# A change to a kernel

A Trainium2 kernel in raw Bass. Each change is traced through the code before it is run; then its result is given, and at the end why.

## The inputs

The reference program's inputs, by name, type and shape:

~~~text
L0_attn_x: float32 [8, 1024, 256]
L0_attn_Wq: float32 [16, 256, 16]
L0_attn_Wk: float32 [16, 256, 16]
L0_attn_Wv: float32 [16, 256, 16]
L0_ffn_Wg: float32 [256, 1024]
L0_ffn_bg: float32 [1024]
L0_ffn_Wu: float32 [256, 1024]
L0_ffn_bu: float32 [1024]
L0_ffn_Wd: float32 [1024, 256]
L0_ffn_bd: float32 [256]
L0_ffn_Wq: float32 [256, 512]
L0_ffn_keys: float32 [4, 64, 2, 64]
L0_ffn_down_embed: float32 [1024, 256]
L0_ffn_up_embed: float32 [1024, 256]
L1_attn_wq: float32 [128, 256]
L1_attn_wk: float32 [128, 256]
L1_attn_wv: float32 [128, 256]
L1_attn_wo: float32 [256, 128]
L1_ffn_Wm: float32 [256, 256]
L1_ffn_bm: float32 [256]
L1_ffn_expert_emb: float32 [32, 16]
L1_ffn_W1: float32 [16, 32, 128]
L1_ffn_b1: float32 [16, 128]
L1_ffn_W2: float32 [16, 128, 32]
L1_ffn_b2: float32 [16, 32]
L1_ffn_Wo: float32 [256, 256]
L1_ffn_bo: float32 [256]
~~~

## The kernel

This version passes the check below. Parts that the changes do not touch are left out, as marked.

~~~python
from contextlib import ExitStack
import numpy as np
import concourse.bass as bass
from concourse import mybir
F32 = mybir.dt.float32
BF16 = mybir.dt.bfloat16
F32R = mybir.dt.float32r
ALU = mybir.AluOpType
ACT = mybir.ActivationFunctionType
AX = mybir.AxisListType
P = 128
D = 256
DC = D // P
T = 1024
KT = T // P
BANK = 512
EPS = 1e-5
FAR = -1e30
def wait(engine, sem, value):
    if not isinstance(value, int) or value > 0:
        engine.wait_ge(sem, value)
# ... lines 22 to 42 left out
def ln_scales(nc, STATS, MEAN, RS, tag, loads=None, consts=None):
    with ExitStack() as ctx:
# ... lines 45 to 47 left out
        with nc.Block() as block:
# ... lines 49 to 57 left out
            def _(dve):
# ... lines 59 to 66 left out
                nc.vector.scalar_tensor_tensor(out=VE, in0=DM, scalar=0.25, in1=VE,
                                               op0=ALU.mult, op1=ALU.add).then_inc(var_ready, 1)
# ... lines 69 to 83 left out
def causal_attention(nc, x, X, STATS, MEAN, RS, B, Wq, Wk, Wv, ident, identb):
    H, HS = Wq.shape[0], Wq.shape[2]
    HH = H // 2
    G = 4
    PARTS_Q = (0, 0, 1, 1, 0, 2)
    PARTS_K = (0, 1, 0, 1, 2, 0)
    K6 = len(PARTS_Q) * HS
    K9 = K6 + 3
    SCALE = 1.0 / float(np.sqrt(D))
    MAXU = sorted(((h, n, qt, kc) for qt in range(KT) for kc in range(qt // 4 + 1)
                   for n in (min(2, BANK // min(BANK, (qt + 1) * P - kc * BANK)),) for h in range(0, G, n)),
                  key=lambda u: (u[0] + u[1], u))
    SCORES = [(g, kt, j, c) for g in range(2) for kt in range(KT) for j in range(G) for c in range(kt // 4, 2)]
    def back_pieces():
        out = []
# ... lines 99 to 113 stand in the diff
            head = VALUES + (projections(third_hf) if third_hf is not None else [])
# ... lines 115 to 122 stand in the diff
                    done += columns[at]
                    at += 1
                after[min(at, len(BACK) - 1)].append(u)
                spent += c
        after[OUT_AT].append(("o", 0))
        after[-1].append(("o", 1))
        return after
    NPT = 8
    with ExitStack() as ctx:
        def sb(name, shape, dt=F32):
            return ctx.enter_context(nc.sbuf_tensor(name, shape, dt))
        def sem(name):
            return ctx.enter_context(nc.semaphore(name))
        wq = sb("wq_sb", [P, DC, H, HS])
        wk = sb("wk_sb", [P, DC, H, HS])
        wv = sb("wv_sb", [P, DC, H, HS])
        maskq = sb("mask_query_major", [P, P], BF16)
        maskk = sb("mask_key_major", [P, P], BF16)
        XT = sb("xnT", [P, DC, T])
        V = sb("values", [P, 2, KT, HH, 32])
        QS = sb("q_stack", [P, 2, HH, T], BF16)
        KS = sb("k_stack", [P, 2, HH, T], BF16)
        PT = sb("probsT", [P, NPT, T])
        REM = sb("split_rest", [P, BANK])
        PC = sb("split_parts", [P, 2, 3, BANK], BF16)
        M2 = sb("maxima", [P, HH, KT, 2])
        NM = sb("row_max", [P, 2, G * KT])
# ... lines 150 to 152 left out
        RZ = sb("recip_sum", [P, 4, G])
        XN = OS[:, 0:2 * D].rearrange("p (s d) -> p s d", s=2)
        ON = REM[:, 0:4 * G * HS].rearrange("p (t j d) -> p t j d", t=4, j=G)
        F = [ctx.enter_context(nc.psum_tensor(f"front{i}", [P, BANK], F32)) for i in range(3)]
        ST = [ctx.enter_context(nc.psum_tensor(f"scoresT{i}", [P, BANK], F32)) for i in range(3)]
        PV = ctx.enter_context(nc.psum_tensor("pv", [P, 2 * BANK], F32))
# ... lines 159 to 161 left out
        consts_ready = sem("consts_ready")
# ... lines 163 to 191 left out
        def consts(pool):
            nc.gpsimd.memset(maskq[:, :], 0.0).then_inc(masks_zeroed, 1)
            nc.gpsimd.memset(maskk[:, :], 0.0).then_inc(masks_zeroed, 1)
            nc.gpsimd.memset(V[:, :, :, :, HS:32], 0.0).then_inc(masks_zeroed, 1)
            pool.wait_ge(masks_zeroed, 3)
            nc.gpsimd.memset(KS[K6:K9, :, :, :], 1.0).then_inc(consts_ready, 1)
            pool.wait_ge(consts_ready, 1)
            nc.gpsimd.affine_select(out=maskq[:, :], in_=maskq[:, :], compare_op=ALU.is_ge, fill=FAR,
                                    base=0, pattern=[[-1, P]], channel_multiplier=1).then_inc(consts_ready, 1)
            nc.gpsimd.affine_select(out=maskk[:, :], in_=maskk[:, :], compare_op=ALU.is_ge, fill=FAR,
                                    base=0, pattern=[[1, P]], channel_multiplier=-1).then_inc(consts_ready, 1)
            nc.gpsimd.memset(V[:, :, :, :, HS:HS + 1], 1.0).then_inc(consts_ready, 1)
# ... lines 204 to 249 left out
        def _(pe):
            pe.sem_inc(pv_done, 2)
            pe.wait_ge(weights_in, 16 * 3 * DC)
            pe.wait_ge(consts_ready, 4)
            def fill(unit, base, k, b, hf):
# ... lines 255 to 260 left out
                elif unit == ("p", 0) and hf == 0:
                    pe.wait_ge(front_free, AHEAD + base + k + 3)
# ... lines 263 to 266 left out
                pe.wait_ge(front_free, AHEAD + base + k + 1)
# ... lines 268 to 298 left out
            def turn_out(b, base, k, hf, g):
                pe.wait_ge(out_ready, 4 * b + 2 * hf + g + 2)
                for c in range(2):
                    pe.wait_ge(front_free, AHEAD + base + k + 1)
# ... lines 303 to 308 left out
            def scores(b, hf, g, kt, j):
                h = G * g + j
                if kt == 0 and j == 0:
                    pe.wait_ge(maxrows_in[g], 16 * (2 * b + hf + 1))
                for c in range(kt // 4, 2):
                    i = SCORES.index((g, kt, j, c)) + hf * len(SCORES)
                    pe.wait_ge(probs_ready, SPB * b + i + 1)
                    bank = ST[i % 3]
                    q0 = max(kt * P, c * BANK)
                    at = q0 - c * BANK
                    diag = c == kt // 4
                    mm = nc.tensor.matmul(bank[:, at:BANK], KS[0:K9, hf, h, kt * P:(kt + 1) * P],
                                          QS[0:K9, hf, h, q0:(c + 1) * BANK], start=True, stop=not diag)
# ... lines 322 to 338 stand in the diff
                    if piece[0] == "s":
                        scores(b, hf, *piece[1:])
                    else:
                        values(b, hf, *piece[1:])
                    for unit in after:
                        k = fill(unit, base, k, *((b, hf) if unit[0] == "o" else third if unit[0] in "xp" else following))
                return k
            k0 = 0
            for unit in projections(0) + VALUES:
                k0 = fill(unit, 0, k0, 0, 0)
            for unit in projections(1):
                k0 = fill(unit, 0, k0, 0, 1)
            for unit in MAXIMA:
                k0 = fill(unit, 0, k0, 0, 0)
            if B > 1:
                with pe.Fori(0, B - 1) as b:
# ... lines 355 to 360 left out
        def _(act):
            act.sem_inc(probs_ready, 3)
            act.sem_inc(out_ready, 1)
            with act.Fori(0, B) as b:
                for i, (g, kt, j, c) in enumerate(SCORES + SCORES):
# ... lines 366 to 370 left out
                    q0 = max(kt * P, c * BANK)
# ... lines 372 to 377 left out
                    nc.scalar.activation(OS[:, :], PV[:, :], ACT.Copy).then_inc(out_ready, 1)
        @block.vector
        def _(dve):
            dve.sem_inc(front_free, AHEAD + 3)
            dve.sem_inc(outs_added, 1)
            nc.vector.memset(M2[:, :, :, :], -3e38)
            def norm(b, t):
                nc.vector.tensor_scalar(XN[:, t % 2, :], X[:, KT * b + t, :], MEAN[:, bass.ds(KT * b + t, 1)],
                                        RS[:, bass.ds(KT * b + t, 1)], ALU.subtract, ALU.mult).then_inc(xn_ready, 1)
            def empty(unit, base, k, b, hf):
# ... lines 388 to 397 left out
                dve.wait_ge(front_done, base + k + 1)
# ... lines 399 to 407 left out
                elif kind == "p":
                    u = unit[1]
                    pc = PC[:, u % 2, :, :]
                    wait(dve, parts_stored[u % 2], 16 * (2 * n + u // 2))
                    nc.vector.tensor_copy(pc[:, 0, :], bank[:, :])
                    dve.drain()
                    nc.vector.tensor_tensor(REM[:, :], bank[:, :], pc[:, 0, :], ALU.subtract).then_inc(front_free, 1)
# ... lines 415 to 417 left out
                    nc.vector.tensor_tensor(pc[:, 2, :], REM[:, :], pc[:, 1, :], ALU.subtract).then_inc(parts_ready, 1)
                elif kind == "m":
# ... lines 420 to 422 left out
                    nc.vector.tensor_reduce(M2[:, hs, qt, kc], bank[:, 0:heads * w].rearrange("p (h k) -> p h k", h=heads),
                                            AX.X, ALU.max).then_inc(front_free, 1)
# ... lines 425 to 429 left out
                elif kind == "t":
                    wait(dve, maxp_stored, 16 * (2 * n + unit[1]))
# ... lines 432 to 434 left out
                    nc.vector.scalar_tensor_tensor(out=MREM[:, :], in0=turned, scalar=-1.0, in1=MP[:, 0, :],
                                                   op0=ALU.mult, op1=ALU.subtract).then_inc(front_free, 1)
# ... lines 437 to 439 left out
                    nc.vector.tensor_tensor(MP[:, 2, :], MREM[:, :], MP[:, 1, :], ALU.subtract).then_inc(maxp_ready, 1)
                return k + 1
            def add_out(b, base, k, hf, g):
                for c in range(2):
                    dve.wait_ge(front_done, base + k + 1)
# ... lines 445 to 447 left out
                    nc.vector.tensor_tensor(ON, o[:, :, :, 0:HS], RZ[:, :, :].unsqueeze(3).to_broadcast([P, 4, G, HS]),
                                            ALU.mult).then_inc(front_free, 1)
# ... lines 450 to 452 left out
                    add = nc.vector.tensor_tensor(xs, xs, ON.rearrange("p t j d -> p t (j d)"), ALU.add)
                    k += 1
                add.then_inc(outs_added, 1)
# ... lines 456 to 478 left out
def expert_weights(nc, WQ, KY, DN, loaded, MT, DT, WQT, KB, ident):
    NK, _, H, KD = KY.shape
    NB = DN.shape[1]
    with ExitStack() as ctx:
# ... lines 483 to 485 left out
        zeroed = ctx.enter_context(nc.semaphore("prep_zeroed"))
        PAIRS = [(p, r) for p in range(2) for r in range(H // 2)]
        with nc.Block() as block:
            @block.tensor
            def _(pe):
                pe.wait_ge(loaded, 16 * (DC + 3))
                n = 0
                for s, r in PAIRS:
                    wait(pe, copied, n - 1)
# ... lines 495 to 499 left out
                for s, r in PAIRS:
                    wait(pe, copied, n - 1)
# ... lines 502 to 505 left out
                for c in range(DC):
                    wait(pe, copied, n)
# ... lines 508 to 512 left out
                for b in range(NB):
                    wait(pe, copied, n - 1)
# ... lines 515 to 542 left out
def expert_ffn(nc, X, STATS, MEAN, RS, B, Wg, bg, Wu, bu, Wd, bd, Wq, keys, down, up, ident):
    H, NK, _, KD = keys.shape
    NE = down.shape[0]
# ... lines 546 to 549 left out
    TT = 4
    TM = TT * P
    NM = B * KT // TT
    TOPK = 8
    with ExitStack() as ctx:
        def sb(name, shape, dt=F32):
            return ctx.enter_context(nc.sbuf_tensor(name, shape, dt))
        def sem(name):
            return ctx.enter_context(nc.semaphore(name))
# ... lines 559 to 571 left out
        E = sb("pair_exp", [P, 2, NE])
        S = sb("expert_weight", [P, TT, NE])
        SD = sb("silu_down", [P, NB, TM])
        GS = sb("silu_gate", [P, 2, TM])
# ... lines 576 to 582 left out
        RZ = sb("recip_z", [P, H])
# ... lines 584 to 592 left out
        def loads(sp):
# ... lines 594 to 599 left out
            for dst, src in moves:
                sp.dma_start(dst, src).then_inc(weights_in, 16)
# ... lines 602 to 613 left out
        F = [ctx.enter_context(nc.psum_tensor(f"front0_{i}", [P, BANK], F32)) for i in range(2)]
# ... lines 615 to 724 left out
        def _(pool):
            pool.wait_ge(weights_in, ALL_IN)
            with pool.Fori(0, NM) as m:
                pool.wait_ge(xn_ready, TT * (m + 1))
                xs = X[:, bass.ds(TT * m, TT), :]
                nc.gpsimd.tensor_tensor(xs, xs, bdr[:, :].unsqueeze(1).to_broadcast([P, TT, D]), ALU.add).then_inc(biased, 1)
                for t in range(TT):
                    pool.wait_ge(front_free, 2 * TT * m + TT + t + 3)
                    for h in range(H):
                        pool.wait_ge(a_free, H * TT * m + H * t + h + 1)
                        nc.gpsimd.tensor_tensor(A[:, h, :].rearrange("p (i j) -> p i j", i=NR),
                                                SM[:, t, 0, h, 0:NR].unsqueeze(2).to_broadcast([P, NR, NK]),
                                                SM[:, t, 1, h, :].unsqueeze(1).to_broadcast([P, NR, NK]),
                                                ALU.add).then_inc(a_ready, 1)
        @block.scalar
        def _(act):
            act.wait_ge(weights_in, ALL_IN)
            act.sem_inc(front_free, 2)
            act.sem_inc(dg_free, 2)
# ... lines 744 to 789 left out
        def _(dve):
            dve.wait_ge(weights_in, ALL_IN)
            dve.sem_inc(h_done, 2)
            dve.sem_inc(a_free, H)
            dve.sem_inc(e_free, 2)
            dve.sem_inc(w_ready, 1)
            dve.sem_inc(out_free, 2)
# ... lines 797 to 801 left out
            def tops(m, t):
                dve.wait_ge(front_free, 2 * TT * m + TT + t + 3)
                dve.sem_inc(tiles_begun, 1)
# ... lines 805 to 818 left out
                dve.sem_inc(t8_ready, 1)
# ... lines 820 to 825 left out
            def choose(m, t, h):
                top = T8[:, t % 2, :, :]
                dve.wait_ge(e_ready, H * (TT * m + t) + h + 1)
                nc.vector.scalar_tensor_tensor(out=E[:, h % 2, :], in0=A[:, h, :], scalar=top[:, h, TOPK - 1:TOPK],
                                               in1=E[:, h % 2, :], op0=ALU.is_ge, op1=ALU.mult).then_inc(a_free, 1)
                dve.drain()
                if h == 0:
                    nc.vector.tensor_scalar(S[:, t, :], E[:, 0, :], RZ[:, 0:1], None, ALU.mult).then_inc(e_free, 1)
# ... lines 834 to 843 left out
                nc.vector.tensor_tensor(S[:, t, NE - 1:NE], S[:, t, NE - 1:NE], SUM[:, :], ALU.add).then_inc(s_ready, 1)
            def hidden(m, f):
                dve.wait_ge(u_done, FB * m + f + 1)
                dve.wait_ge(dg_free, (NB + FB) * m + NB + f + 3)
                nc.vector.scalar_tensor_tensor(out=HT[:, f, :], in0=UB[f % 2][:, :], scalar=buc[:, f:f + 1],
                                               in1=GS[:, f % 2, :], op0=ALU.add, op1=ALU.mult).then_inc(h_done, 1)
            def weigh(m, t):
                tok = slice(t * P, (t + 1) * P)
                dve.wait_ge(st_done, TT * m + t + 1)
                nc.vector.tensor_tensor(SD[:, :, tok], SP[:, :, :], SD[:, :, tok], ALU.mult).then_inc(w_ready, 1)
            def add(m, t):
# ... lines 855 to 905 left out
def rotary_attention(nc, X, STATS, MEAN, RS, B, Wq, Wk, Wv, Wo, cos_d, sin_d, ident):
    HD = Wq.shape[0]
# ... lines 908 to 913 left out
    with ExitStack() as ctx:
        def sb(name, shape, dt=F32):
            return ctx.enter_context(nc.sbuf_tensor(name, shape, dt))
        def sem(name):
            return ctx.enter_context(nc.semaphore(name))
        RAW = sb("w_raw", [P, 4, D])
        WT = sb("w_turned", [P, 5, DC, HD])
        WOT = sb("woT", [HD, D])
# ... lines 922 to 929 left out
        V = sb("values1", [P, 2, KT, HD])
        PQ = sb("probs", [P, 2, T])
        PT = sb("probsT1", [P, 2, KT, P])
# ... lines 933 to 936 left out
        RZ = sb("recip_sum1", [P, 4])
        F = [ctx.enter_context(nc.psum_tensor(f"front1_{i}", [P, BANK], F32)) for i in range(2)]
        SC = ctx.enter_context(nc.psum_tensor("scores1", [P, T], F32))
        TP = ctx.enter_context(nc.psum_tensor("turned1", [P, KT, P], F32))
        OP = ctx.enter_context(nc.psum_tensor("pv1", [P, BANK], F32))
# ... lines 942 to 956 left out
        def loads(sp):
            for i, w in enumerate((Wq, Wk, Wv)):
                sp.dma_start(RAW[0:HD, i, :], w).then_inc(weights_in, 16)
# ... lines 960 to 966 left out
        def _(pe):
            pe.sem_inc(turned_done, 2)
            pe.sem_inc(pv_done, 2)
            pe.sem_inc(out_done, 2)
# ... lines 971 to 977 left out
            def fill(b, u):
# ... lines 979 to 1045 left out
        def _(act):
            act.sem_inc(exp_done, 1)
            act.sem_inc(turned_act, 1)
            act.sem_inc(ot_ready, 1)
            with act.Fori(0, B) as b:
                for t in range(KT + 1):
# ... lines 1052 to 1062 left out
                    if t >= 1:
                        act.wait_ge(pv_done, n + 2)
                        act.wait_ge(out_done, n)
                        nc.scalar.activation(OT[:, (t - 1) % 2, :], OP[:, 0:P], ACT.Copy).then_inc(ot_ready, 1)
        @block.vector
        def _(dve):
            dve.sem_inc(front_free, 2)
            dve.sem_inc(turned_dve, 1)
            dve.sem_inc(x_added, 1)
            dve.wait_ge(weights_in, 16 * 6)
            half = HD // 2
            for i in range(4):
                dve.wait_ge(front_done, i + 1)
                if i < 2:
                    src = F[i % 2][:, 0:D].rearrange("p (c h two) -> p c h two", c=DC, two=2)
# ... lines 1078 to 1080 left out
                    nc.vector.tensor_copy(WT[:, 2 * i + 1, :, half:HD], src[:, :, :, 0]).then_inc(front_free, 1)
                else:
                    dst = WT[:, 4, :, :] if i == 2 else WOT[:, :].rearrange("p (c h) -> p c h", c=2)
                    nc.vector.tensor_copy(dst, F[i % 2][:, 0:D].rearrange("p (c h) -> p c h", c=DC)).then_inc(front_free, 1)
            def norm(b, t):
                nc.vector.tensor_scalar(XN[:, t, :], X[:, KT * b + t, :], MEAN[:, bass.ds(KT * b + t, 1)],
                                        RS[:, bass.ds(KT * b + t, 1)], ALU.subtract, ALU.mult).then_inc(xn_ready, 1)
            def empty(b, par, u):
# ... lines 1089 to 1099 left out
                else:
                    _, side, q, swapped = UNITS[u]
                    tok = slice(q * BANK, (q + 1) * BANK)
                    if not swapped:
                        nc.vector.tensor_tensor(RC[:, :], bank[:, :], COS[:, tok], ALU.mult).then_inc(front_free, 1)
# ... lines 1105 to 1110 left out
            def tiles(b, par, last):
                for t in range(KT + 2):
# ... lines 1113 to 1117 left out
                    if t < KT:
# ... lines 1119 to 1122 left out
                        nc.vector.tensor_scalar(NB[:, t % 2:t % 2 + 1], MX[:, t % 2, 0:1], MX[:, t % 2, 1:2], -SCALE,
                                                ALU.max, ALU.mult).then_inc(max_ready, 1)
# ... lines 1125 to 1140 left out
                    if not last:
                        for u in UNITS_AT[t]:
                            empty(b + 1, 1 - par, u)
# ... lines 1144 to 1147 left out
            if B > 2:
                with dve.Fori(0, B // 2 - 1) as i:
                    tiles(2 * i, 0, False)
                    tiles(2 * i + 1, 1, False)
            tiles(B - 2, 0, False)
            tiles(B - 1, 1, True)
def mixture_ffn(nc, X, STATS, MEAN, RS, B, Wm, bm, emb, W1, b1, W2, b2, Wo, bo, out, ident):
    HD, E = emb.shape
    I = W1.shape[2]
    G = P // HD
    HC = D // P
    H = G * HC
    TT = 4
# ... lines 1161 to 1166 stand in the diff
        def sem(name):
            return ctx.enter_context(nc.semaphore(name))
        wm = sb("wm_sb", [P, DC, D])
        wo = sb("wo_sb", [P, HC, D])
        w1 = sb("w1_sb", [P, E, I])
        w1s = sb("w1_stack", [P, E, I], F32R)
        w2 = sb("w2_sb", [I, E, HD])
        embd = sb("emb_diag", [P, G, E])
        bmc = sb("bm_col", [P, HC])
# ... lines 1176 to 1191 stand in the diff
        MK = sb("gate_mask", [P, TT, H, E])
# ... lines 1193 to 1218 stand in the diff
        misc_free = sem("misc_free")
        lm_ready = sem("lm_ready")
        ex_ready = sem("ex_ready")
        gates_ready = sem("gates_ready")
# ... lines 1223 to 1230 stand in the diff
                 (wo[:, :, :], Wo.rearrange("(c p) n -> p c n", p=P)),
                 (w2[:, :, :], W2.rearrange("e i o -> i e o")),
                 (bmc[:, :], bm.rearrange("(c p) -> p c", p=P)),
                 (b1c[:, :], b1.rearrange("e i -> i e")),
                 (bor[:, :], bo.rearrange("(a d) -> a d", a=1).to_broadcast([P, D]))]
        for j in range(G):
            row = slice(HD * j, HD * (j + 1))
            moves += [(w1[row, :, :], W1.rearrange("e d i -> d e i")), (b2c[row, :], b2.rearrange("e o -> o e")),
                      (embd[row, j, :], emb)]
        ALL_IN = 16 * len(moves)
        def loads(sp):
            sp.wait_ge(zeroed, 1)
            for dst, src in moves:
# ... lines 1244 to 1298 stand in the diff
                for c in range(DC):
                    mm = nc.tensor.transpose(MB[:, c * P:(c + 1) * P], XN[:, t, c * P:(c + 1) * P], ident[:, :])
                mm.then_inc(misc_done, 1)
            def project(m, h, k):
                pe.wait_ge(misc_free, k + 1)
                for c in range(DC):
                    mm = nc.tensor.matmul(MB[:, :], wm[:, c, h * P:(h + 1) * P], XT[:, c, :],
                                          start=(c == 0), stop=(c == DC - 1))
                mm.then_inc(misc_done, 1)
            def logits(m, _, k):
                pe.wait_ge(misc_free, k + 1)
                for t in range(TT):
                    for h in range(HC):
                        mm = nc.tensor.matmul(MB[:, t * P + h * G * E:t * P + (h + 1) * G * E],
                                              HX[:, h, t * P:(t + 1) * P], embd[:, :, :], start=True, stop=True)
                mm.then_inc(misc_done, 1)
            def turn_gates(m, _, k):
                pe.wait_ge(gates_ready, m + 1)
                pe.wait_ge(misc_free, k + 1)
                for t in range(TT):
                    mm = nc.tensor.transpose(MB[:, t * P:(t + 1) * P], EXP[:, t, :], ident[:, :])
# ... lines 1320 to 1349 stand in the diff
            front = {"x": turn_x, "h": project, "l": logits, "g": turn_gates}
# ... lines 1351 to 1362 stand in the diff
                    if u in FRONT_AT and FRONT_AT[u][0] != "w" and not last:
                        part, t = FRONT_AT[u]
                        front[part](m + 1, t, k)
                        k += 1
                return k
            k = 0
            for part, t in FRONT:
# ... lines 1370 to 1376 stand in the diff
                with pe.Fori(0, NM // 2 - 1) as i:
# ... lines 1378 to 1388 stand in the diff
                xs = X[:, bass.ds(TT * m, TT), :]
                nc.gpsimd.tensor_tensor(xs, xs, bor[:, :].unsqueeze(1).to_broadcast([P, TT, D]), ALU.add)\
                  .then_inc(biased, 1)
# ... lines 1392 to 1402 stand in the diff
                sum_up(2 * i, 0)
                sum_up(2 * i + 1, 1)
# ... lines 1405 to 1435 stand in the diff
                                            RS[:, bass.ds(TT * m + t, 1)], ALU.subtract, ALU.mult).then_inc(xn_ready, 1)
            def turn_x(m, t, k):
                dve.wait_ge(misc_done, k + 1)
                nc.vector.tensor_copy(XT[:, :, t * P:(t + 1) * P], MB[:, 0:D].rearrange("p (c t) -> p c t", c=DC))\
                  .then_inc(misc_free, 1)
            def project(m, h, k):
                dve.wait_ge(misc_done, k + 1)
                nc.vector.tensor_scalar(HX[:, h, :], MB[:, :], bmc[:, h:h + 1], None, ALU.add)\
                  .then_inc(misc_free, 1)
                dve.drain()
                wait(dve, slices_stored[h], 16 * m)
                nc.vector.tensor_copy(PCH[:, h, 0, :], HX[:, h, :])
# ... lines 1448 to 1454 stand in the diff
                dve.drain()
                for t in range(TT):
                    for h in range(H):
                        nc.vector.max(M8[:, t, h, :], LS[:, t, h, :])
                dve.drain()
                flat = lambda a: a.rearrange("p t h e -> p (t h) e")
                ls, m8 = flat(LS[:, :, :, :]), flat(M8[:, :, :, :])
                nc.vector.tensor_tensor(flat(LM[:, :, :, :]), ls, m8[:, :, 0:1].to_broadcast([P, TT * H, E]), ALU.subtract)\
# ... lines 1463 to 1491 stand in the diff
                dve.wait_ge(misc_done, k + 1)
# ... lines 1493 to 1514 stand in the diff
                        k += 1
                    if u in FRONT_AT and not last:
                        part, t = FRONT_AT[u]
                        front[part](m + 1, t, k)
                        k += part != "w"
                return k
            def split_w1():
                nc.vector.tensor_copy(w1s[:, :, :], w1[:, :, :])
                dve.drain()
                low = slice(2 * HD, 4 * HD)
                nc.vector.tensor_tensor(w1s[low, :, :], w1[low, :, :], w1s[low, :, :].bitcast(F32), ALU.subtract)\
                  .then_inc(w1_ready, 1)
            norm(0)
            k = 0
# ... lines 1529 to 1541 stand in the diff
    with ExitStack() as ctx:
        zeroed = ctx.enter_context(nc.semaphore("ident_zeroed"))
        made = ctx.enter_context(nc.semaphore("ident_made"))
        with nc.Block() as block:
            @block.gpsimd
            def _(pool):
                for m in (ident, identb):
                    nc.gpsimd.memset(m[:, :], 0.0).then_inc(zeroed, 1)
                pool.wait_ge(zeroed, 2)
                for m in (ident, identb):
                    nc.gpsimd.affine_select(out=m[:, :], in_=m[:, :], compare_op=ALU.not_equal, fill=1.0,
                                            base=0, pattern=[[-1, P]], channel_multiplier=1).then_inc(made, 1)
                pool.wait_ge(made, 2)
def program(nc, a, out):
    B = a["L0_attn_x"].shape[0]
    NT = B * KT
    with ExitStack() as ctx:
        X = ctx.enter_context(nc.sbuf_tensor("x_tiles", [P, NT, D], F32))
# ... lines 1560 to 1599 left out
~~~

## The check

Each version is built for the chip and then run in the instruction-level simulator with its race detector on. The run must end, and the outputs must be finite and agree with the reference within bounds. A version can fail by a data race, a semaphore race, a deadlock, NaN or inf, wrong values, a read of memory that it has not written, or a refusal by the build. The simulator fills memory that was never written with NaN and refuses most reads of bytes that still belong to an earlier tile.

## Change 1, to the kernel above

~~~diff
--- before.py
+++ after.py
@@ -99,15 +99,15 @@
         for g in range(2):
             for kt in range(KT + 1):
                 out += [("s", g, kt, j) for j in range(G) if kt < KT]
-                out += [("v", g, kt - 1, c, j) for c in range((kt - 1) // 4, 2) for j in range(G) if kt > 0]
+                out += [("v", g, kt - 1, c) for c in range((kt - 1) // 4, 2) if kt > 0]
         return out
     def projections(hf):
         return [("x", t) for t in range(KT) if hf == 0] + [("p", u) for u in range(4)]
     VALUES = [("v", q) for q in range(2)]
     MAXIMA = [u for g in range(2) for u in [("m", g, *m) for m in MAXU] + [("t", g)]]
     BACK = back_pieces()
-    FIRST_MAX = 24
-    OUT_AT = len(BACK) // 2 + 14
+    FIRST_MAX = 15
+    OUT_AT = len(BACK) // 2 + 9
     def filling(next_hf, third_hf):
         after = [[] for _ in BACK]
         if next_hf is not None:
@@ -115,8 +115,8 @@
             for i, u in enumerate(head):
                 after[i].append(u)
             cost = [100 + (u[3] * min(BANK, (u[4] + 1) * P - u[5] * BANK) if u[0] == "m" else BANK) for u in MAXIMA]
-            columns = [100 + T - p[2] * P if p[0] == "s" else 100 + (p[3] + 1) * BANK - max(p[2] * P, p[3] * BANK)
-                       for p in BACK]
+            columns = [200 + T - p[2] * P if p[0] == "s" else
+                       300 + 4 * ((p[3] + 1) * BANK - max(p[2] * P, p[3] * BANK)) for p in BACK]
             done, spent, at = 0, 0, FIRST_MAX
             for u, c in zip(MAXIMA, cost):
                 while done * sum(cost) < spent * sum(columns[FIRST_MAX:]):
@@ -322,17 +322,18 @@
                     if diag:
                         mm = nc.tensor.matmul(bank[:, at:at + P], identb[:, :], maskk[:, :], start=False, stop=True)
                     mm.then_inc(scores_ready, 1)
-            def values(b, hf, g, kt, c, j):
+            def values(b, hf, g, kt, c):
                 x = ((2 * hf + g) * KT + kt) * G
-                if c == kt // 4 and j == 0:
+                if c == kt // 4:
                     pe.wait_ge(probs_ready, SPB * b + hf * len(SCORES) + SCORES.index((g, kt, G - 1, 1)) + 4)
                     if kt == 0:
                         pe.wait_ge(out_ready, 4 * b + 2 * hf + g + 1)
                 q0 = max(kt * P, c * BANK)
-                mm = nc.tensor.matmul(PV[32 * j:32 * (j + 1), q0:(c + 1) * BANK], V[:, hf, kt, G * g + j, :],
-                                      PT[:, (x + j) % NPT, q0:(c + 1) * BANK],
-                                      start=(kt == 0), stop=(kt == 4 * c + 3), tile_position=(0, 32 * j))
-                if c == 1 and j == G - 1:
+                for j in range(G):
+                    mm = nc.tensor.matmul(PV[32 * j:32 * (j + 1), q0:(c + 1) * BANK], V[:, hf, kt, G * g + j, :],
+                                          PT[:, (x + j) % NPT, q0:(c + 1) * BANK],
+                                          start=(kt == 0), stop=(kt == 4 * c + 3), tile_position=(0, 32 * j))
+                if c == 1:
                     mm.then_inc(pv_done, 1)
             def step(b, hf, base, k, following, third):
                 for piece, after in zip(BACK, filling(following[1], third[1])):
@@ -1161,6 +1162,9 @@
     TM = TT * P
     NM = B * KT // TT
     NU = HC * E
+    NP = 2 * NU
+    HPB = 3
+    GSLOTS = 8
     with ExitStack() as ctx:
         def sb(name, shape, dt=F32):
             return ctx.enter_context(nc.sbuf_tensor(name, shape, dt))
@@ -1176,16 +1180,13 @@
         b1c = sb("b1_col", [I, E])
         b2c = sb("b2_col", [P, E])
         bor = sb("bo_rows", [P, D])
-        SEL = sb("gate_spread", [3 * HD, E // 2, G, HD], BF16)
         XN = sb("xn2", [P, TT, D])
         XT = sb("xnT2", [P, DC, TM])
         HX = sb("slices", [P, HC, TM])
-        REM = sb("split_rest2", [P, TM])
         PCH = sb("slice_parts", [P, HC, 2, TM], F32R)
-        PCG = sb("gate_parts", [P, 3, TM], BF16)
         HS = sb("slice_stack", [P, 2, H, TM], F32R)
-        GT = sb("gate_stack", [3 * HD, 2, 2 * HC, TM], BF16)
         EXP = sb("gates", [P, TT, P])
+        GTS = sb("gates_turned", [P, TM])
         LS = sb("logits", [P, TT, H, E])
         LM = sb("logits_less_max", [P, TT, H, E])
         EX = sb("gate_exp", [P, TT, H, E])
@@ -1193,26 +1194,23 @@
         M8 = sb("top_logits", [P, TT, H, 8])
         RZ = sb("gate_recip", [P, TT, H])
         GH = sb("gelu_out", [I, 4, 2, TM])
-        GS = sb("gates_spread", [P, 2, TM])
+        GS = sb("gates_spread", [P, GSLOTS, TM])
         Y = sb("gated", [P, 2, TM])
         CM = sb("combined", [P, 2, HC, TM])
-        HP = [ctx.enter_context(nc.psum_tensor(f"hidden{i}", [P, 2, TM], F32)) for i in range(2)]
-        OP = [ctx.enter_context(nc.psum_tensor(f"expert_out{i}", [P, TM], F32)) for i in range(2)]
-        GP = ctx.enter_context(nc.psum_tensor("gate_bank", [P, TM], F32))
+        HP = [ctx.enter_context(nc.psum_tensor(f"hidden{i}", [P, 2, TM], F32)) for i in range(HPB)]
+        OP = ctx.enter_context(nc.psum_tensor("expert_out", [P, TM], F32))
         MB = ctx.enter_context(nc.psum_tensor("misc_bank", [P, TM], F32))
         slice_d = nc.dram_tensor("slice_scratch", [2, 2, D, TM], F32).ap()
-        gate_d = nc.dram_tensor("gate_scratch", [2, 3, P, TM], BF16).ap()
+        gate_d = nc.dram_tensor("gate_scratch", [2, P, TM], F32).ap()
         stored = sem("x_stored")
         slices_ready = sem("slices_ready")
         slices_stored = [sem(f"slices_stored{c}") for c in range(HC)]
         slices_in = sem("slices_in")
-        gparts_ready = sem("gparts_ready")
         gates_stored = sem("gates_stored")
-        gates_in = sem("gates_in")
+        gate_in = [sem(f"gate_in{i}") for i in range(GSLOTS)]
         w1_ready = sem("w1_ready")
         weights_in = sem("weights2_in")
         zeroed = sem("zeroed2")
-        consts_ready = sem("consts2_ready")
         xn_ready = sem("xn2_ready")
         biased = sem("biased2")
         misc_done = sem("misc_done")
@@ -1223,8 +1221,6 @@
         a_done = sem("a_done")
         gelu_done = sem("gelu_done")
         o_done = sem("o_done")
-        g_done = sem("g_done")
-        gs_ready = sem("gs_ready")
         y_ready = sem("y_ready")
         y_added = sem("y_added")
         moves = [(wm[:, :, :], Wm.rearrange("(c p) n -> p c n", p=P)),
@@ -1244,55 +1240,57 @@
                 sp.dma_start(dst, src, allow_slow_non_contiguous=True).then_inc(weights_in, 16)
         def consts(pool):
             nc.gpsimd.memset(embd[:, :, :], 0.0).then_inc(zeroed, 1)
-            pool.wait_ge(zeroed, 1)
-            nc.gpsimd.memset(SEL[:, :, :, :], 0.0).then_inc(consts_ready, 1)
-            pool.wait_ge(consts_ready, 1)
-            for s in range(3):
-                nc.gpsimd.affine_select(out=SEL[:, :, :, :], in_=SEL[:, :, :, :], compare_op=ALU.not_equal, fill=1.0,
-                                        base=-HD * s, pattern=[[-1, E // 2], [-(E // 2), G], [0, HD]],
-                                        channel_multiplier=1).then_inc(consts_ready, 1)
-                pool.wait_ge(consts_ready, s + 2)
         ln_scales(nc, STATS, MEAN, RS, "f1", loads, consts)
         block = ctx.enter_context(nc.Block())
         FRONT = [("x", 0), ("x", 1), ("x", 2), ("x", 3), ("h", 0), ("h", 1), ("l", 0), ("w", 0), ("g", 0)]
-        OUTPUT_AT = dict(zip(range(2, 2 + TT), range(TT)))
-        FRONT_AT = dict(zip((6, 7, 8, 9, 11, 13, 16, 20, 24), FRONT))
-        EXP_AT = 18
+        OUTPUT_AT = dict(zip(range(3, 3 + TT), range(TT)))
+        FRONT_AT = dict(zip((7, 8, 9, 10, 11, 13, 15, 18, 21), FRONT))
+        EXP_AT = 16
+        NORM_AT = 2
+        OUT_STORE_AT, SLICES_AT = 10, 20
         FPB = TT + HC + 2
         def before(m):
             return FPB if isinstance(m, int) and m == 0 else (FPB + TT) * m + FPB - TT
+        tiles_out = out.rearrange("b (t p) d -> p (b t) d", p=P)
         @block.sync
         def _(sp):
-            def front_io(m, par):
+            def slices(m, par):
                 for c in range(HC):
                     sp.wait_ge(slices_ready, HC * m + c + 1)
                     sp.dma_start(slice_d[par, :, c * P:(c + 1) * P, :].rearrange("s r t -> r s t"),
-                                 PCH[:, c, :, :].bitcast(F32))\
-                      .then_inc(slices_stored[c], 16)
+                                 PCH[:, c, :, :].bitcast(F32)).then_inc(slices_stored[c], 16)
                 for c in range(HC):
                     sp.wait_ge(slices_stored[c], 16 * (m + 1))
                 for s, part in enumerate((0, 1, 0, 1)):
                     sp.dma_start(HS[HD * s:HD * (s + 1), par, :, :].bitcast(F32),
                                  slice_d[par, part].rearrange("(h d) t -> d h t", d=HD)).then_inc(slices_in, 16)
-                sp.wait_ge(gparts_ready, m + 1)
-                sp.dma_start(gate_d[par].rearrange("s r t -> r s t"), PCG[:, :, :]).then_inc(gates_stored, 16)
+            def store_gates(m, par):
+                sp.wait_ge(misc_free, before(m) + 1)
+                sp.dma_start(gate_d[par], GTS[:, :]).then_inc(gates_stored, 16)
                 sp.wait_ge(gates_stored, 16 * (m + 1))
-                for s in range(3):
-                    sp.dma_start(GT[HD * s:HD * (s + 1), par, :, :],
-                                 gate_d[par, s].rearrange("(g r) t -> r g t", r=HD)).then_inc(gates_in, 16)
-            with sp.Fori(0, NM // 2) as i:
-                front_io(2 * i, 0)
-                front_io(2 * i + 1, 1)
-            for b in range(B):
-                sp.wait_ge(misc_free, (before(2 * b + 2) if b < B - 1 else before(NM - 1) + TT) + TT + 1)
-                sp.dma_start(out[b].rearrange("(t p) d -> p t d", p=P), X[:, KT * b:KT * (b + 1), :])\
-                  .then_inc(stored, 16)
-            sp.wait_ge(stored, 16 * B)
+            def one_block(m, par, first, last):
+                for u in range(NU):
+                    hc, e = divmod(u, E)
+                    if not first or u >= GSLOTS:
+                        sp.wait_ge(y_ready, NU * m + u - GSLOTS + 2)
+                    spread = gate_d[par].rearrange("(c j e) t -> c e j t", c=HC, e=E)[hc, e].unsqueeze(1)
+                    sp.dma_start(GS[:, u % GSLOTS, :], spread.to_broadcast([G, HD, TM])).then_inc(gate_in[u % GSLOTS], 16)
+                    if u == SLICES_AT and not last:
+                        slices(m + 1, 1 - par)
+                if not last:
+                    store_gates(m + 1, 1 - par)
+            slices(0, 0)
+            store_gates(0, 0)
+            for m in range(NM):
+                one_block(m, m % 2, m == 0, m == NM - 1)
+            for t in range(TT):
+                sp.wait_ge(misc_free, before(NM - 1) + TT + t + 2)
+                sp.dma_start(tiles_out[:, TT * (NM - 1) + t, :], X[:, TT * (NM - 1) + t, :]).then_inc(stored, 16)
+            sp.wait_ge(stored, 16 * (NM - 1 + TT))
         @block.tensor
         def _(pe):
             pe.sem_inc(o_done, 2)
             pe.wait_ge(weights_in, ALL_IN)
-            pe.wait_ge(consts_ready, 4)
             def turn_x(m, t, k):
                 pe.wait_ge(xn_ready, TT * m + t + 1)
                 pe.wait_ge(misc_free, k + 1)
@@ -1320,30 +1318,32 @@
                 mm.then_inc(misc_done, 1)
             def output(m, par, t, k):
                 if t == 0:
-                    pe.wait_ge(y_added, NU * m + NU + 3)
+                    pe.wait_ge(y_added, NU * m + NU + 1)
                 pe.wait_ge(misc_free, k + 1)
                 for h in range(HC):
                     mm = nc.tensor.matmul(MB[:, 0:D], CM[:, par, h, t * P:(t + 1) * P], wo[:, h, :],
                                           start=(h == 0), stop=(h == HC - 1))
                 mm.then_inc(misc_done, 1)
-            def hidden(m, par, u):
+            def hidden(m, par, u, first):
                 hc, e = divmod(u, E)
                 for p in range(2):
-                    pe.wait_ge(gelu_done, 2 * (NU * m + u) + p + 1)
+                    k = 2 * u + p
+                    if k >= HPB:
+                        pe.wait_ge(gelu_done, NP * m + k - HPB + 1)
+                    elif not first:
+                        held = next(i for i in range(NP - 1, 0, -1) if i % HPB == k)
+                        pe.wait_ge(gelu_done, NP * m - NP + held + 1)
                     for j in range(2):
-                        h = G * hc + 2 * p + j
-                        mm = nc.tensor.matmul(HP[p][:, j, :], w1s[:, e, :], HS[:, par, h, :], start=True, stop=True)
+                        mm = nc.tensor.matmul(HP[k % HPB][:, j, :], w1s[:, e, :], HS[:, par, G * hc + 2 * p + j, :],
+                                              start=True, stop=True)
                     mm.then_inc(a_done, 1)
-            def expert_out(m, par, u):
+            def expert_out(m, u):
                 hc, e = divmod(u, E)
                 n = NU * m + u
-                pe.wait_ge(gs_ready, n + 1)
-                nc.tensor.matmul(GP[:, :], SEL[:, e % (E // 2), :, :], GT[:, par, 2 * hc + e // (E // 2), :],
-                                 start=True, stop=True).then_inc(g_done, 1)
-                pe.wait_ge(gelu_done, 2 * n + 4)
                 pe.wait_ge(y_ready, n + 1)
+                pe.wait_ge(gelu_done, 2 * n + 2)
                 for j in range(G):
-                    mm = nc.tensor.matmul(OP[u % 2][HD * j:HD * (j + 1), :], w2[:, e, :],
+                    mm = nc.tensor.matmul(OP[HD * j:HD * (j + 1), :], w2[:, e, :],
                                           GH[:, (2 * u + j // 2) % 4, j % 2, :], start=True, stop=True,
                                           tile_position=(0, HD * j))
                 mm.then_inc(o_done, 1)
@@ -1351,12 +1351,12 @@
             def one_block(m, par, first, last):
                 k = before(m)
                 pe.wait_ge(slices_in, 16 * 4 * (m + 1))
-                pe.wait_ge(gates_in, 16 * 3 * (m + 1))
-                for u in range(NU + 1):
-                    if u < NU:
-                        hidden(m, par, u)
+                for u in range(NU):
+                    hidden(m, par, u, first)
                     if u >= 1:
-                        expert_out(m, par, u - 1)
+                        expert_out(m, u - 1)
+                    elif not first:
+                        expert_out(m - 1, NU - 1)
                     if u in OUTPUT_AT and not first:
                         output(m - 1, 1 - par, OUTPUT_AT[u], k)
                         k += 1
@@ -1370,7 +1370,6 @@
                 if part != "w":
                     front[part](0, t, k)
                     k += 1
-            pe.wait_ge(misc_free, FPB + 1)
             pe.wait_ge(w1_ready, 1)
             one_block(0, 0, True, False)
             if NM > 2:
@@ -1378,11 +1377,12 @@
                     one_block(2 * i + 1, 1, False, False)
                     one_block(2 * i + 2, 0, False, False)
             k = one_block(NM - 1, 1, False, True)
+            expert_out(NM - 1, NU - 1)
             for t in range(TT):
                 output(NM - 1, 1, t, k + t)
         @block.gpsimd
         def _(pool):
-            pool.sem_inc(y_added, 3)
+            pool.sem_inc(y_added, 1)
             pool.wait_ge(weights_in, ALL_IN)
             def sum_up(m, par):
                 pool.wait_ge(xn_ready, TT * (m + 1))
@@ -1392,11 +1392,11 @@
                 for u in range(NU):
                     hc, e = divmod(u, E)
                     n = NU * m + u
-                    pool.wait_ge(y_ready, n + 3)
-                    pool.wait_ge(y_added, n + 3)
+                    pool.wait_ge(y_ready, n + 2)
                     if e == 0:
                         pool.sem_inc(y_added, 1)
                     else:
+                        pool.wait_ge(y_added, n + 1)
                         nc.gpsimd.tensor_tensor(CM[:, par, hc, :], CM[:, par, hc, :], Y[:, u % 2, :], ALU.add)\
                           .then_inc(y_added, 1)
             with pool.Fori(0, NM // 2) as i:
@@ -1405,31 +1405,34 @@
         @block.scalar
         def _(act):
             act.wait_ge(weights_in, ALL_IN)
-            act.sem_inc(gelu_done, 2)
             def gate_exp(m):
                 act.wait_ge(lm_ready, m + 1)
                 nc.scalar.activation(EX[:, :, :, :], LM[:, :, :, :], ACT.Exp).then_inc(ex_ready, 1)
-            def one_block(m, last):
+            def one_block(m, first, last):
                 for u in range(NU):
                     for p in range(2):
                         k = 2 * u + p
-                        act.wait_ge(a_done, 2 * NU * m + k + 1)
+                        act.wait_ge(a_done, NP * m + k + 1)
                         act.wait_ge(o_done, NU * m + u + 1)
-                        nc.scalar.activation(GH[:, k % 4, :, :], HP[p][:, :, :], ACT.Gelu, bias=b1c[:, u % E:u % E + 1])\
+                        nc.scalar.activation(GH[:, k % 4, :, :], HP[k % HPB][:, :, :], ACT.Gelu, bias=b1c[:, u % E:u % E + 1])\
                            .then_inc(gelu_done, 1)
                     if u == EXP_AT and not last:
                         gate_exp(m + 1)
+                    if u == OUT_STORE_AT and not first:
+                        act.wait_ge(misc_free, before(m) + TT + 1)
+                        act.dma_start(tiles_out[:, bass.ds(TT * (m - 1), TT), :], X[:, bass.ds(TT * (m - 1), TT), :])\
+                           .then_inc(stored, 16)
             gate_exp(0)
-            if NM > 1:
-                with act.Fori(0, NM - 1) as m:
-                    one_block(m, False)
-            one_block(NM - 1, True)
+            one_block(0, True, False)
+            if NM > 2:
+                with act.Fori(1, NM - 1) as m:
+                    one_block(m, False, False)
+            one_block(NM - 1, False, True)
         @block.vector
         def _(dve):
             dve.wait_ge(weights_in, ALL_IN)
             dve.sem_inc(misc_free, 1)
-            dve.sem_inc(gs_ready, 1)
-            dve.sem_inc(y_ready, 2)
+            dve.sem_inc(y_ready, 1)
             def norm(m):
                 for t in range(TT):
                     nc.vector.tensor_scalar(XN[:, t, :], X[:, TT * m + t, :], MEAN[:, bass.ds(TT * m + t, 1)],
@@ -1448,7 +1451,6 @@
                 dve.drain()
                 nc.vector.tensor_tensor(PCH[:, h, 1, :], HX[:, h, :], PCH[:, h, 0, :].bitcast(F32), ALU.subtract)\
                   .then_inc(slices_ready, 1)
-                dve.drain()
             def logits(m, _, k):
                 dve.wait_ge(misc_done, k + 1)
                 nc.vector.tensor_copy(LS[:, :, :, :], MB[:, :]).then_inc(misc_free, 1)
@@ -1463,29 +1465,20 @@
                   .then_inc(lm_ready, 1)
                 nc.vector.tensor_tensor(flat(MK[:, :, :, :]), ls, m8[:, :, 1:2].to_broadcast([P, TT * H, E]), ALU.is_ge)
             def weigh(m, _, k):
-                flat = lambda a: a.rearrange("p t h e -> p (t h) e")
                 dve.wait_ge(ex_ready, m + 1)
                 nc.vector.tensor_reduce(RZ[:, :, :], EX[:, :, :, :], AX.X, ALU.add)
                 dve.drain()
                 nc.vector.reciprocal(RZ[:, :, :], RZ[:, :, :])
                 nc.vector.tensor_tensor(EX[:, :, :, :], EX[:, :, :, :], MK[:, :, :, :], ALU.mult)
                 dve.drain()
-                for g in range(2):
-                    src = EX[:, :, :, :].rearrange("p t (c j) (g e) -> p g (t c) j e", c=HC, g=2)
-                    dst = EXP[:, :, :].rearrange("p t (c g j e) -> p g (t c) j e", c=HC, g=2, j=G)
-                    rz = RZ[:, :, :].rearrange("p t (c j) -> p (t c) j", c=HC).unsqueeze(3)
-                    mult = nc.vector.tensor_tensor(dst[:, g], src[:, g], rz.to_broadcast([P, TT * HC, G, E // 2]), ALU.mult)
-                mult.then_inc(gates_ready, 1)
+                rz = RZ[:, :, :].rearrange("p t h -> p (t h)").unsqueeze(2)
+                nc.vector.tensor_tensor(EXP[:, :, :].rearrange("p t (h e) -> p (t h) e", e=E),
+                                        EX[:, :, :, :].rearrange("p t h e -> p (t h) e"),
+                                        rz.to_broadcast([P, TT * H, E]), ALU.mult).then_inc(gates_ready, 1)
             def turn_gates(m, _, k):
                 dve.wait_ge(misc_done, k + 1)
                 wait(dve, gates_stored, 16 * m)
-                nc.vector.tensor_copy(PCG[:, 0, :], MB[:, :])
-                dve.drain()
-                nc.vector.tensor_tensor(REM[:, :], MB[:, :], PCG[:, 0, :], ALU.subtract).then_inc(misc_free, 1)
-                dve.drain()
-                nc.vector.tensor_copy(PCG[:, 1, :], REM[:, :])
-                dve.drain()
-                nc.vector.tensor_tensor(PCG[:, 2, :], REM[:, :], PCG[:, 1, :], ALU.subtract).then_inc(gparts_ready, 1)
+                nc.vector.tensor_copy(GTS[:, :], MB[:, :]).then_inc(misc_free, 1)
             def output(m, t, k):
                 if t == 0:
                     dve.wait_ge(biased, m + 1)
@@ -1493,22 +1486,24 @@
                 nc.vector.tensor_tensor(X[:, TT * m + t, :], X[:, TT * m + t, :], MB[:, 0:D], ALU.add)\
                   .then_inc(misc_free, 1)
             def gate_unit(m, par, u):
+                hc, e = divmod(u, E)
                 n = NU * m + u
-                dve.wait_ge(g_done, n + 1)
-                nc.vector.tensor_copy(GS[:, u % 2, :], GP[:, :]).then_inc(gs_ready, 1)
-                dve.drain()
                 dve.wait_ge(o_done, n + 3)
-                dve.wait_ge(y_added, n + 2)
-                hc, e = divmod(u, E)
-                nc.vector.scalar_tensor_tensor(out=Y[:, u % 2, :] if e else CM[:, par, hc, :], in0=OP[u % 2][:, :],
-                                               scalar=b2c[:, e:e + 1], in1=GS[:, u % 2, :], op0=ALU.add, op1=ALU.mult).then_inc(y_ready, 1)
+                dve.wait_ge(gate_in[u % GSLOTS], 16 * (NU // GSLOTS * m + u // GSLOTS + 1))
+                if e:
+                    wait(dve, y_added, n)
+                nc.vector.scalar_tensor_tensor(out=Y[:, u % 2, :] if e else CM[:, par, hc, :], in0=OP[:, :],
+                                               scalar=b2c[:, e:e + 1], in1=GS[:, u % GSLOTS, :], op0=ALU.add,
+                                               op1=ALU.mult).then_inc(y_ready, 1)
             front = {"x": turn_x, "h": project, "l": logits, "w": weigh, "g": turn_gates}
             def one_block(m, par, first, last):
                 k = before(m)
-                for u in range(NU + 1):
+                for u in range(NU):
                     if u >= 1:
                         gate_unit(m, par, u - 1)
-                    if u == 1 and not last:
+                    elif not first:
+                        gate_unit(m - 1, 1 - par, NU - 1)
+                    if u == NORM_AT and not last:
                         norm(m + 1)
                     if u in OUTPUT_AT and not first:
                         output(m - 1, OUTPUT_AT[u], k)
@@ -1529,13 +1524,15 @@
             for part, t in FRONT:
                 front[part](0, t, k)
                 k += part != "w"
-            split_w1()
+                if part == "l":
+                    split_w1()
             one_block(0, 0, True, False)
             if NM > 2:
                 with dve.Fori(0, NM // 2 - 1) as i:
                     one_block(2 * i + 1, 1, False, False)
                     one_block(2 * i + 2, 0, False, False)
             k = one_block(NM - 1, 1, False, True)
+            gate_unit(NM - 1, 1, NU - 1)
             for t in range(TT):
                 output(NM - 1, t, k + t)
 def make_idents(nc, ident, identb):
~~~

### Trace

1. Hunks in order.
- Attention `back_pieces`: one `("v", g, kt, c)` piece per column half. `FIRST_MAX` is 15, `OUT_AT` is half plus 9, and `columns` is reweighted.
- `values`: the four `j` matmuls sit in one piece; `pv_done`.
- Mixture sizes: `NP`, `HPB = 3`, `GSLOTS = 8`.
- Buffers: `SEL`, `REM`, `PCG`, `GT` go; `GTS` comes; `GS` grows to 8 slots. PSUM: three `HP`, one `OP`, no `GP`. `gate_d` is fp32.
- Semaphores: `gate_in[8]` in; `gparts_ready`, `gates_in`, `consts_ready`, `g_done`, `gs_ready` out.
- SP: `slices`, `store_gates`, gate spreads by DMA. ACT stores the output.
- PE: `hidden`, `expert_out`, block tails.
- Pool: `y_added` starts at 1, and its wait moves into the `else`.
- DVE: `weigh`, `turn_gates`, `gate_unit`, `split_w1` placement.

2. Attention pieces. Each `g` has 32 score and 12 value pieces, so BACK is 88 and `OUT_AT` is 53. Index 53 is `("v", 1, 0, 1)`. Could `turn_out` wait on something PE has not issued? All values of g=0 end at index 43, and index 52 already waits for `out_ready` at 4b+2hf+2, the same value. The head has at most 14 units, below 15. `columns[at]` cannot run past the end, since `done` equals the full sum at 88 while `spent` stays below the full cost. `p[3]` is still `c`.

3. `values`: `c == kt // 4` waits for the probabilities of all four heads, and `pv_done` follows j=3 of c=1. The matmul order is unchanged. The left-out ACT waits keep their counts.

4. Space. HD=32, G=4, E=16, H=8, NU=32, TM=512. PSUM: 3×2+1+1 = 8 banks. SBUF: 2048+2048+3072+8192 go, 2048+12288 come, so it shrinks by 1 KiB.

5. Gate path. `weigh` fills EXP columns as (h e); the transpose makes them rows, and `"(c j e) t -> c e j t"` at `[hc, e]` picks G rows repeated HD times. That is the partition order of `OP`. Source [4,32,512] and destination [128,512] hold equal counts, and a DMA source may repeat under the Trainium skill's DMA page. Whether the builder wants equal ranks is not printed.

6. `store_gates(m)` waits `misc_free >= before(m) + 1`. For m=0: 1+8 uses = 9 = `before(0)+1`. For m=1: 17. The `g` unit is last in each block (u=21), so GTS is written. `wait(dve, gates_stored, 16 * m)` guards its reuse. Overwriting `gate_d[1-par]`: by u=31 SP has seen `y_ready` at 32m+25, past every spread consumer of block m-1.

7. GS slots. `y_ready` starts at 1 and is n+2 after unit n. A spread for n waits n-6, so unit n-8 is done. `gate_in` waits 16·(4m+u//8+1), with one DMA in flight per slot. At `SLICES_AT` SP blocks on `slices_ready`, raised at u=11 and 13, while spreads through u=20 are issued, so there is no cycle.

8. `HP` ring. k>=3 waits for gelu k-3. At a later block's start, slot 0 was held by 63, slot 1 by 61 and slot 2 by 62; `held` gives these. The wait for gelu 63 needs o_done of unit 29, issued at u=30. `expert_out(n)` waits `y_ready` n+1 (unit n-1 read OP) and `gelu_done` 2n+2. ACT's o_done at n+1 means unit n-2, the prior owner of the GH pair. `expert_out(m-1, 31)` comes after `hidden(m, 0)`, and ACT needs it only at u=1. No cycle appears.

9. Output. ACT waits `before(m)+TT+1`; outputs at u=3..6 precede fronts at u=7, so the count names them. SP's last waits are before+TT+t+2, matching the final counts. `stored` totals NM-1+4 DMAs, and only the full total is awaited. Batch stride is KT tile strides, so `(b t)` merges.

10. `split_w1` after `l`: `w1_ready` is awaited by PE before block 0, and a drain separates cast from subtraction. The drain removed from `project` preceded no DVE read of the last PCH part. Without SEL, `consts_ready` has no reader; `zeroed` still guards `embd`.

11. `y_added` on Pool. Before, every unit did `pool.wait_ge(y_added, n + 3)`, so the preceding add had completed before `pool.sem_inc(y_added, 1)`. Now e == 0 waits only `y_ready` at n+2. Can the increment of unit 16 overtake the add of unit 15? DVE's unit 16 writes CM directly, and `if e:` skips its `y_added` wait, so `y_ready = 18` says nothing about add 15. The skill's PSUM page states that a sequencer-only semaphore operation waits for earlier instructions to be dispatched, not completed. So the bare increment is not ordered behind add 15's completion increment.

12. Who reads the ambiguous count? DVE's unit 17 does `wait(dve, y_added, n)` with 17, meant as 1 + units 0..15. It is also met by 1 + units 0..14 + unit 16. Unit 17 then writes `Y[:, 1, :]`, which add 15 reads. Next is PE's `output`: `y_added >= NU * m + NU + 1` can be met by the next block's unit-0 increment in place of add 31, since Pool has no wait on add 31 before it. PE would then read CM too early. Other units close: their adds wait `y_added >= n + 1`.

13. Is the window closed by timing? Normally add 15 finishes while the next unit's gelu pair runs, so values would probably come out right. That is pace, not an order, and no printed wait supplies one.

14. Weighing. Slots, banks, block tails and drain counts hold. The unresolved fault is one `y_added` wait that different increments can meet, at unit 17 and at each `output`; a data race on Y or CM is its consequence. The forecast is a semaphore race, with doubt over whether the checker treats a Pool increment as following the add before it, and a smaller doubt over the DMA ranks.

Verdict before the run: it fails with a semaphore race (chance of passing: 42 in 100).

### Result

The version failed with a semaphore race.

~~~text
SemaphoreRace: DVE (I-16643) waits for semaphore $203 y_added >= 17, which can be met by Pool (I-15360) (incremented it to 16), Pool (I-15365) (incremented it to 17) and also by Pool (I-15360) (incremented it to 16), Pool (I-15369) (incremented it to 18): on hardware the wait may pass after either.
~~~

## Trying a fix

Steps 11 and 12 found this fault: Pool's bare increment for unit 16 (I-15369, to 18) has no wait on the completion of unit 15's add (I-15365, to 17), so DVE's `y_added >= 17` at unit 17 may pass on either.

~~~diff
--- before.py
+++ after.py
@@ -1394,8 +1394,8 @@
                     n = NU * m + u
                     pool.wait_ge(y_ready, n + 2)
+                    pool.wait_ge(y_added, n + 1)
                     if e == 0:
                         pool.sem_inc(y_added, 1)
                     else:
-                        pool.wait_ge(y_added, n + 1)
                         nc.gpsimd.tensor_tensor(CM[:, par, hc, :], CM[:, par, hc, :], Y[:, u % 2, :], ALU.add)\
                           .then_inc(y_added, 1)
~~~

Before unit n the count is 1 for the start plus n for units 0 to n-1, so a wait for n + 1 in both branches orders every `y_added` increment behind the previous one. That covers DVE's unit 17 and the wait in PE's `output`, also across blocks. Unit 0 waits for 1, already supplied. Pool waits only on its own earlier work, so no cycle arises. The remaining risk is a second race, or wrong values, hidden by this message. Chance of passing: 85 in 100.

The patched version passed the check.

The pass confirms that the early wait removes the reported ambiguity and that no second fault shows in the check; the patched version was not run on a chip. It cures the fault. "Pool waits only on its own earlier work" holds for the added wait alone: Pool still waits for `y_ready`, which DVE raises. Given up is Pool's bare increment at `e == 0` running ahead of the previous add. No other printed place needs mending.

## Why change 1 failed

The message gives the rule: a wait must not be able to pass on different sets of increments. An increment that the wait does not count is safe when it is ordered after the wait or after the increments that the wait counts. Before the change, `pool.wait_ge(y_added, n + 3)` stood ahead of both branches, with a start of 3.

The output on a chip could be harmed. The Trainium skill's PSUM page says sequencer-only operations wait for dispatch, not completion; unit 17 could then overwrite `Y[:, 1, :]` while add 15 reads it. Wrong output on a chip: not run.

The trace in hindsight. The forecast before the first run was right. Step 11 decided it by asking whether "the increment of unit 16" can overtake add 15; step 12 named the wait that the message prints.

Step 12's "Other units close" is false: unit 1 of each later block has the same fault. Unit 33 waits for 33, which 1 + units 0 to 30 + the bare increment of unit 32 also gives, while add 31 may still read `Y[:, 1, :]`.

The second place it named, PE's `output` wait at `NU * m + NU + 1`, is likewise ambiguous in the failing code for every block but the last; the message does not report it. Step 14's "at each `output`" is too wide: after the last block no bare increment follows, and the awaited `NU * NM + 1` is the semaphore's final count. The patched version has neither ambiguity, since unit 32 first waits for 33. Its pass also settles step 5's doubt on DMA ranks for the build. Step 3 leaned on left-out ACT waits.

To carry over. When a change narrows a wait to one branch, check whether the other branch makes a bare semaphore increment: that is safe when it is ordered after the previous compute instruction's increment of the same semaphore, or after every wait that counts the earlier increment but not the bare one. Otherwise such a wait may be met without the compute instruction, as here.
